# PSUM bank assignment for the early transposes, and the order of the split, transpose and gate steps around them

A Trainium2 kernel in raw Bass, reviewed for correctness before it was run.

## The reference

~~~python
import numpy as np
import jax
import jax.numpy as jnp
def _softmax(x, axis=-1):
    return jax.nn.softmax(x, axis=axis)
def _gelu(x):
    return jax.nn.gelu(x, approximate=True)
def _silu(x):
    return jax.nn.silu(x)
def _sigmoid(x):
    return jax.nn.sigmoid(x)
def _layernorm(x, axis=-1, eps=1e-05):
    m = jnp.mean(x, axis=axis, keepdims=True)
    v = jnp.var(x, axis=axis, keepdims=True)
    return (x - m) / jnp.sqrt(v + eps)
def _scatter_add(tgt, idx, src, axis=0):
    return tgt.at[idx].add(src)
def _segment_sum(src, seg, n):
    return jax.ops.segment_sum(src, seg, n)
kernel_name = 'mk_adaln_ffn_d2_seqx_r8_fbfce9'
def setup_inputs(seed: int=0):
    np.random.seed(seed)
    _w = jnp.asarray
    def _rec_inputs():
        import jax
        import jax.numpy as jnp
        _rk = jax.random.key(seed)
        x = -0.000125 + 0.9999 * jax.random.normal(jax.random.fold_in(_rk, 1), (32, 32, 512), jnp.float32)
        _lenS = 32 - jax.random.randint(jax.random.fold_in(_rk, 7), (32,), 0, max(1, 32 // 4) + 1, jnp.int32)
        _lenS2 = 32 - jax.random.randint(jax.random.fold_in(_rk, 8), (32,), 0, max(1, 32 // 4) + 1, jnp.int32)
        itok_B_3_7 = jax.random.randint(jax.random.fold_in(_rk, 11), (32,), 3, 8, jnp.int32)
        itok_B_0_7 = jax.random.randint(jax.random.fold_in(_rk, 12), (32,), 0, 8, jnp.int32)
        return (x, itok_B_3_7, itok_B_0_7)
    x, itok_B_3_7, itok_B_0_7 = _rec_inputs()
    def _L0_cond_setup():
        import jax, jax.numpy as jnp
        import numpy as np
        RANK = 16
        ALPHA = 16.0
        SCALING = ALPHA / RANK
        N_ADAPTERS = 8
        IN_F = 512
        OUT_F = 512
        BATCH = 4
        SEQ = 256
        key = jax.random.key(seed)
        kx, ka, kb, ki = jax.random.split(key, 4)
        x = jax.random.normal(kx, (BATCH, SEQ, IN_F), dtype=jnp.float32)
        A = jax.random.normal(ka, (N_ADAPTERS, OUT_F, RANK), dtype=jnp.float32) * 0.02
        B = jax.random.normal(kb, (N_ADAPTERS, RANK, IN_F), dtype=jnp.float32) * 0.02
        adapter_ids = jax.random.randint(ki, (BATCH,), 0, N_ADAPTERS, dtype=jnp.int32)
        return {'x': x, 'A': A, 'B': B, 'adapter_ids': adapter_ids}
    _L0_cond_all = _L0_cond_setup()
    _L0_cond_in = {k: v for k, v in _L0_cond_all.items() if k in ('A', 'B')}
    del _L0_cond_all
    def _L0_ffn_setup():
        import jax, jax.numpy as jnp
        import numpy as np
        R = 16
        NUM_EXPERTS = 8
        TOP_K = 2
        LORA_ALPHA = 32
        SCALING = LORA_ALPHA / R
        key = jax.random.key(seed)
        ks = jax.random.split(key, 6)
        d_in, d_out = (512, 512)
        x = jax.random.normal(ks[0], (4, 256, d_in), dtype=jnp.float32)
        W_base = jax.random.normal(ks[1], (d_out, d_in), dtype=jnp.float32) * 0.02
        b_base = jax.random.normal(ks[2], (d_out,), dtype=jnp.float32) * 0.02
        W_router = jax.random.normal(ks[3], (NUM_EXPERTS, d_in), dtype=jnp.float32) * 0.01
        A = jax.random.normal(ks[4], (NUM_EXPERTS, R, d_in), dtype=jnp.float32) * 0.02
        B = jax.random.normal(ks[5], (NUM_EXPERTS, d_out, R), dtype=jnp.float32) * 0.02
        return {'x': x, 'W_base': W_base, 'b_base': b_base, 'W_router': W_router, 'A': A, 'B': B}
    _L0_ffn_all = _L0_ffn_setup()
    _L0_ffn_in = {k: v for k, v in _L0_ffn_all.items() if k in ('W_base', 'b_base', 'W_router', 'A', 'B')}
    del _L0_ffn_all
    def _L1_cond_setup():
        import jax, jax.numpy as jnp
        import numpy as np
        TOP_K = 2
        LANG_BIAS = 5.0
        SCALING = 32.0 / 16.0
        LANGUAGE_PAD_ID = -1
        key = jax.random.key(seed)
        ks = jax.random.split(key, 6)
        B, T, D, O, E, R = (4, 256, 512, 512, 8, 16)
        x = jax.random.normal(ks[0], (B, T, D), dtype=jnp.float32)
        language_ids = jax.random.randint(ks[1], (B,), 0, E).astype(jnp.int64)
        W = jax.random.normal(ks[2], (O, D), dtype=jnp.float32) * (1.0 / np.sqrt(D))
        Wr = jax.random.normal(ks[3], (E, D), dtype=jnp.float32) * (1.0 / np.sqrt(D))
        A = jax.random.normal(ks[4], (E, R, D), dtype=jnp.float32) * (1.0 / np.sqrt(D))
        Bm = jax.random.normal(ks[5], (O, R), dtype=jnp.float32) * 0.0
        Bm = jnp.broadcast_to(Bm, (E, O, R)) + jax.random.normal(ks[5], (E, O, R), dtype=jnp.float32) * 0.02
        return {'x': x, 'language_ids': language_ids, 'W': W, 'Wr': Wr, 'A': A, 'B': Bm}
    _L1_cond_all = _L1_cond_setup()
    _L1_cond_in = {k: v for k, v in _L1_cond_all.items() if k in ('W', 'Wr', 'A', 'B')}
    del _L1_cond_all
    def _L1_ffn_setup():
        import jax, jax.numpy as jnp
        import numpy as np
        LORA_R = 16
        SCALE = 16.0 / np.sqrt(16.0)
        NUM_EXPERTS = 4
        TOP_K = 2
        IN_F = 512
        OUT_F = 512
        key = jax.random.key(seed)
        k_x, k_a, k_b, k_r = jax.random.split(key, 4)
        x = jax.random.normal(k_x, (2, 256, IN_F), dtype=jnp.float32)
        A = jax.random.normal(k_a, (NUM_EXPERTS, LORA_R, IN_F), dtype=jnp.float32) * (1.0 / np.sqrt(IN_F))
        B = jax.random.normal(k_b, (NUM_EXPERTS, OUT_F, LORA_R), dtype=jnp.float32) * 0.02
        Wr = jax.random.normal(k_r, (NUM_EXPERTS, IN_F), dtype=jnp.float32) * 0.02
        return {'x': x, 'A': A, 'B': B, 'Wr': Wr}
    _L1_ffn_all = _L1_ffn_setup()
    _L1_ffn_in = {k: v for k, v in _L1_ffn_all.items() if k in ('A', 'B', 'Wr')}
    del _L1_ffn_all
    return {'x': x, 'itok_B_3_7': itok_B_3_7, 'itok_B_0_7': itok_B_0_7, 'L0_cond_A': _L0_cond_in['A'], 'L0_cond_B': _L0_cond_in['B'], 'L0_ffn_W_base': _L0_ffn_in['W_base'], 'L0_ffn_b_base': _L0_ffn_in['b_base'], 'L0_ffn_W_router': _L0_ffn_in['W_router'], 'L0_ffn_A': _L0_ffn_in['A'], 'L0_ffn_B': _L0_ffn_in['B'], 'L1_cond_W': _L1_cond_in['W'], 'L1_cond_Wr': _L1_cond_in['Wr'], 'L1_cond_A': _L1_cond_in['A'], 'L1_cond_B': _L1_cond_in['B'], 'L1_ffn_A': _L1_ffn_in['A'], 'L1_ffn_B': _L1_ffn_in['B'], 'L1_ffn_Wr': _L1_ffn_in['Wr']}
def reference(x, itok_B_3_7, itok_B_0_7, L0_cond_A, L0_cond_B, L0_ffn_W_base, L0_ffn_b_base, L0_ffn_W_router, L0_ffn_A, L0_ffn_B, L1_cond_W, L1_cond_Wr, L1_cond_A, L1_cond_B, L1_ffn_A, L1_ffn_B, L1_ffn_Wr):
    import jax
    import jax.numpy as jnp
    def _L0_cond_ref(x, A, B, adapter_ids):
        import jax, jax.numpy as jnp
        import numpy as np
        RANK = 16
        ALPHA = 16.0
        SCALING = ALPHA / RANK
        N_ADAPTERS = 8
        IN_F = 512
        OUT_F = 512
        BATCH = 4
        SEQ = 256
        B_sel = B[adapter_ids]
        A_sel = A[adapter_ids]
        Bx = jnp.einsum('bni,bri->bnr', x, B_sel)
        out = jnp.einsum('bnr,bor->bno', Bx, A_sel)
        return out * SCALING
    def _L0_ffn_ref(x, W_base, b_base, W_router, A, B):
        import jax, jax.numpy as jnp
        import numpy as np
        R = 16
        NUM_EXPERTS = 8
        TOP_K = 2
        LORA_ALPHA = 32
        SCALING = LORA_ALPHA / R
        orig_shape = x.shape
        d_in = x.shape[-1]
        x_flat = x.reshape(-1, d_in)
        logits = x_flat @ W_router.T
        probs = jax.nn.softmax(logits, axis=-1)
        topk_probs, topk_idx = jax.lax.top_k(probs, TOP_K)
        topk_probs = topk_probs / jnp.sum(topk_probs, axis=-1, keepdims=True)
        onehot = jax.nn.one_hot(topk_idx, NUM_EXPERTS, dtype=x.dtype)
        combine = jnp.einsum('nk,nke->ne', topk_probs, onehot)
        h = jnp.einsum('nd,erd->ner', x_flat, A)
        hw = h * combine[:, :, None]
        expert_out = jnp.einsum('ner,eor->no', hw, B) * SCALING
        base_out = x_flat @ W_base.T + b_base
        out = base_out + expert_out
        return out.reshape(*orig_shape[:-1], W_base.shape[0])
    def _L1_cond_ref(x, language_ids, W, Wr, A, B):
        import jax, jax.numpy as jnp
        import numpy as np
        TOP_K = 2
        LANG_BIAS = 5.0
        SCALING = 32.0 / 16.0
        LANGUAGE_PAD_ID = -1
        base = jnp.einsum('btd,od->bto', x, W)
        E = Wr.shape[0]
        logits = jnp.einsum('btd,ed->bte', x.astype(jnp.float32), Wr.astype(jnp.float32))
        expert_targets = language_ids
        valid = expert_targets >= 0
        tgt = jnp.where(valid, expert_targets, 0)
        bias = jax.nn.one_hot(tgt, E, dtype=logits.dtype) * LANG_BIAS
        bias = jnp.where(valid[:, None], bias, 0.0)
        logits = logits + bias[:, None, :]
        topw, topi = jax.lax.top_k(logits, TOP_K)
        weights = jax.nn.softmax(topw, axis=-1)
        gates = jnp.sum(jax.nn.one_hot(topi, E, dtype=weights.dtype) * weights[..., None], axis=-2)
        gates = gates.astype(x.dtype)
        h = jnp.einsum('btd,erd->bter', x, A)
        lora_out = jnp.einsum('bter,bte,eor->bto', h, gates, B)
        return base + SCALING * lora_out
    def _L1_ffn_ref(x, A, B, Wr):
        import jax, jax.numpy as jnp
        import numpy as np
        LORA_R = 16
        SCALE = 16.0 / np.sqrt(16.0)
        NUM_EXPERTS = 4
        TOP_K = 2
        IN_F = 512
        OUT_F = 512
        orig_shape = x.shape
        flat = x.reshape(-1, orig_shape[-1])
        logits = flat @ Wr.T
        topk_vals, topk_idx = jax.lax.top_k(logits, TOP_K)
        T = flat.shape[0]
        neg_inf = jnp.finfo(logits.dtype).min
        sparse = jnp.full_like(logits, neg_inf)
        rows = jnp.arange(T)[:, None]
        sparse = sparse.at[rows, topk_idx].set(topk_vals)
        gates = jax.nn.softmax(sparse, axis=-1)
        mid = jnp.einsum('tf,erf->ter', flat, A)
        all_deltas = jnp.einsum('ter,eor->teo', mid, B) * SCALE
        delta = jnp.sum(gates[:, :, None] * all_deltas, axis=1)
        return delta.reshape(*orig_shape[:-1], -1)
    x = x + _L0_ffn_ref(_L0_cond_ref(x, L0_cond_A, L0_cond_B, itok_B_3_7), L0_ffn_W_base, L0_ffn_b_base, L0_ffn_W_router, L0_ffn_A, L0_ffn_B)
    x = x + _L1_ffn_ref(_L1_cond_ref(x, itok_B_0_7, L1_cond_W, L1_cond_Wr, L1_cond_A, L1_cond_B), L1_ffn_A, L1_ffn_B, L1_ffn_Wr)
    return x
_drawn_inputs = setup_inputs
def setup_inputs(seed=0):
    import zlib
    import numpy as np
    out = dict(_drawn_inputs(seed))
    spreads = {}
    factors = {'L0_ffn_W_router': 8.0, 'L0_ffn_A': 7.113, 'L0_ffn_B': 8.0, 'L1_cond_Wr': 3.156}
    for name, (base, spread) in spreads.items():
        noise = np.random.default_rng([zlib.crc32(name.encode()), seed]).standard_normal(out[name].shape)
        drawn = base * np.exp(spread * noise) if base else spread * noise
        out[name] = jnp.asarray(drawn.astype(out[name].dtype))
    for name, factor in factors.items():
        out[name] = (out[name] * factor).astype(out[name].dtype)
    return out
~~~

## The kernel before

This version passed the check below.

~~~python
from contextlib import ExitStack
import concourse.bass as bass
from concourse import mybir
P = 128
F32 = mybir.dt.float32
I32 = mybir.dt.int32
F32R = mybir.dt.float32r
BF16 = mybir.dt.bfloat16
ALU = mybir.AluOpType
ACT = mybir.ActivationFunctionType
AX_X = mybir.AxisListType.X
L0_SCALE = 32.0 / 16.0
L1_SCALE = 32.0 / 16.0
FFN_SCALE = 16.0 / 16.0 ** 0.5
LANG_BIAS = 5.0
TOP_K = 2.0
LEAST = 2.0 ** -126
def adaln_ffn_two_layers(nc, x, ids0, ids1, c0A, c0B, f0W, f0b, f0Wr, f0A, f0B, c1W, c1Wr, c1A, c1B, f1A, f1B, f1Wr, out):
    NB, S, D = x.shape
    N = NB * S
    TILES = N // P
    HALF = TILES // 2
    C = D // P
    E, R = c0B.shape[0], c0B.shape[1]
    ER = E * R
    E4 = f1A.shape[0]
    ER4 = E4 * R
    NPP = ER4 + E4
    N0 = ER + E
    NQ = ER + E + NPP
    TPB = 2
    GROUPS = [range(0, 4), range(4, 6), range(6, 8)]
    HALVES = [range(0, HALF), range(HALF, TILES)]
    assert ER == P and 2 * ER4 == P and D == 4 * P and TPB * NQ <= 512 and TILES == 8
    WARM = [8, 3, 0]
    FILLS = [["c0B", "x1", "x3", "small", "x5", "a0", "f1B", "b0", "b1", "b2", "m2"],
             ["x0", "x2", "f0A", "x4", "x7", "c1A", "a1", "m0", "m1"],
             ["fW0"], ["fW1"], ["fW2", "x6"], ["fW3", "f0B"]]
    COPIED = ["f0A", "small", "f0B", "c1A", "f1B", "b0", "b1", "b2"]
    SPLITS = ["c0B", "x0", "x1", "x2", "x3", "c0A", "fW0", "fW1", "fW2", "fW3", "H0", "M1", "x4", "x5", "x6", "x7", "f0B", "a0", "H1", "f1B", "a1", "m0",
              "m1", "m2"]
    with ExitStack() as ctx:
        def sb(name, shape, dt=F32):
            return ctx.enter_context(nc.sbuf_tensor(name, shape, dt))
        def bank(name):
            return ctx.enter_context(nc.psum_tensor(name, [P, 512], F32))
        def sem(name):
            return ctx.enter_context(nc.semaphore(name))
        def pair(name, shape):
            return sb(name + "_hi", shape, F32R), sb(name + "_lo", shape, F32R)
        x_sb = sb("x_sb", [P, TILES, D])
        c0B_sb = sb("c0B_sb", [P, D])
        c0A_sb = sb("c0A_sb", [P, E, C, R])
        f0W_sb = sb("f0W_sb", [P, C, D])
        f0A_sb = sb("f0A_sb", [P, D])
        f0Wr_sb = sb("f0Wr_sb", [E, D])
        f0b_sb = sb("f0b_sb", [C, P])
        f0B_sb = sb("f0B_sb", [P, E, C, R])
        c1W_sb = sb("c1W_sb", [P, C, D])
        c1Wr_sb = sb("c1Wr_sb", [E, D])
        c1A_sb = sb("c1A_sb", [P, D])
        c1B_sb = sb("c1B_sb", [P, E, C, R])
        pp_sb = sb("pp_sb", [NPP, D])
        f1B_sb = sb("f1B_sb", [P, E4, C, R])
        ids0_i = sb("ids0_i", [P, NB], I32)
        ids1_i = sb("ids1_i", [NB, 1], I32)
        c0A_er = sb("c0A_er", [P, C, E, R])
        f0B_er = sb("f0B_er", [P, C, E, R])
        c1B_er = sb("c1B_er", [P, C, E, R])
        f1B_er = sb("f1B_er", [P, C, E4, R])
        ident = sb("ident", [P, P])
        batch_of_token = sb("batch_of_token", [P, NB, S], BF16)
        part_i = sb("part_i", [P, 1], I32)
        part_f = sb("part_f", [P, 1])
        expert_i = sb("expert_i", [P, E], I32)
        expert_f = sb("expert_f", [P, E])
        at_least = sb("at_least", [P, E, E])
        ids0_f = sb("ids0_f", [P, NB])
        ids1_f = sb("ids1_f", [NB, 1])
        below = sb("below", [P, NB])
        mask0 = sb("mask0", [P, NB])
        lang_bias = sb("lang_bias", [P, E], BF16)
        c0BT = pair("c0BT", [P, C, ER])
        c0A_split = pair("c0A", [P, C, E, R])
        f0WT = pair("f0WT", [P, C, D])
        f0T_narrow = sb("f0T_narrow", [P, C, N0])
        M1 = pair("M1", [P, D])
        M1_narrow = sb("M1_narrow", [P, N0])
        f0BT = pair("f0BT", [P, D])
        bcol = sb("bcol", [P, C])
        ppT = sb("ppT", [P, C, NPP])
        Q = sb("Q", [P, C, NQ])
        c1BP = sb("c1BP", [P, NPP])
        f1BT_hi2 = sb("f1BT_hi2", [P, D], F32R)
        f1BT_lo = sb("f1BT_lo", [ER4, D], F32R)
        BT_full = sb("BT_full", [P, D])
        xT = sb("xT", [P, C, N])
        xTs = pair("xTs", [P, C, N])
        H_full = sb("H_full", [P, N])
        H = pair("H", [P, N])
        logits = sb("logits", [P, 2, HALF, E])
        top = sb("top", [P, 2, HALF])
        shifted = sb("shifted", [P, 2, HALF, E])
        expd = sb("expd", [P, 2, HALF, E])
        ahead = sb("ahead", [P, 2, HALF, E, E])
        before = sb("before", [P, 2, HALF, E, E], BF16)
        rank = sb("rank", [P, 2, HALF, E])
        picked = sb("picked", [P, 2, HALF, E])
        total = sb("total", [P, 2, HALF])
        inv = sb("inv", [P, 2, HALF])
        gated = sb("gated", [P, TILES, ER])
        gatedT = pair("gatedT", [P, N])
        gatedT1 = sb("gatedT1", [P, N])
        mixedT = sb("mixedT", [P, N], F32R)
        out_sb = sb("out_sb", [P, TILES, D])
        wide = [bank("w0"), bank("w1")]
        cbank = [bank(f"c{i}") for i in range(TILES // TPB)]
        tbank = [bank("t0"), bank("t1"), *cbank]
        ld = {k: sem("ld_" + k) for k in ("c0B", "x01", "x23", "xh1", "c0A", "f0W", "f0A", "small", "router", "ids",
                                          "f0B", "c1W", "c1A", "c1B", "f1B", "pp")}
        filled = [sem(f"filled{k}") for k in range(len(FILLS))]
        emptied = [sem(f"emptied{k}") for k in range(len(FILLS))]
        hi_ready = sem("hi_ready")
        lo_ready = sem("lo_ready")
        consts_made = sem("consts_made")
        repacked = sem("repacked")
        pool_step = sem("pool_step")
        setup_step = sem("setup_step")
        lang_ready = sem("lang_ready")
        h0_done = sem("h0_done")
        H_ready = sem("H_ready")
        m1_wide_done = sem("m1_wide_done")
        m1_narrow_done = sem("m1_narrow_done")
        log0_done = sem("log0_done")
        narrow_ready = sem("narrow_ready")
        qp_done = sem("qp_done")
        qp_ready = sem("qp_ready")
        bp_done = sem("bp_done")
        bp_ready = sem("bp_ready")
        xT_ready = sem("xT_ready")
        shifted_ready = sem("shifted_ready")
        exp_ready = sem("exp_ready")
        gated_ready = sem("gated_ready")
        x1T_done = sem("x1T_done")
        x1T_ready = sem("x1T_ready")
        log1_done = sem("log1_done")
        mid_done = sem("mid_done")
        y_done = sem("y_done")
        y_out = sem("y_out")
        tile6_out = sem("tile6_out")
        stored = sem("stored")
        dve_step = sem("dve_step")
        x_tok = x.rearrange("b s d -> (b s) d").rearrange("(i p) d -> p i d", p=P)
        out_tok = out.rearrange("b s d -> (b s) d").rearrange("(i p) d -> p i d", p=P)
        def er_rows(w):
            return w.rearrange("e r d -> (e r) d")
        def four_rows(w):
            return w.rearrange("e (p j) r -> p e (j r)", j=C)
        def o4(ap):
            return ap.rearrange("q (p j) -> q j p", j=C)
        def fill_bank(name):
            return next(k for k, fills in enumerate(FILLS) if name in fills)
        def fill_count(name):
            return FILLS[fill_bank(name)].index(name) + 1
        def copied_count(name):
            return sum(k in COPIED for k in FILLS[fill_bank(name)][:fill_count(name)])
        def split_count(name):
            return SPLITS.index(name) + 1
        def cols(ap, n, at=0):
            return ap[:, at:at + C * n].rearrange("p (c n) -> p c n", n=n)
        def tokens(tiles):
            return slice(tiles[0] * P, (tiles[-1] + 1) * P)
        def er(w, j):
            return w[:, j, :, :].rearrange("p e r -> p (e r)")
        def x1T_bank(h, j):
            return [cbank[2 * h], cbank[2 * h + 1], wide[0], wide[1]][j]
        def y_bank(i):
            return [*wide, *cbank[0:3], *wide, cbank[0]][i]
        WR_AT, B_AT, PP_AT = C * E, 2 * C * E, 2 * C * E + C
        block = ctx.enter_context(nc.Block())
        @block.sync
        def _(sp):
            sp.dma_start(c0B_sb[:, :], er_rows(c0B)).then_inc(ld["c0B"], 16)
            sp.dma_start(x_sb[:, 0:2, :], x_tok[:, 0:2, :]).then_inc(ld["x01"], 16)
            sp.dma_start(x_sb[:, 2:4, :], x_tok[:, 2:4, :]).then_inc(ld["x23"], 16)
            sp.dma_start(f0W_sb[:, :, :], f0W.rearrange("(k p) d -> p k d", p=P)).then_inc(ld["f0W"], 16)
            sp.dma_start(f0A_sb[:, :], er_rows(f0A)).then_inc(ld["f0A"], 16)
            sp.dma_start(c0A_sb[:, :, :, :].rearrange("p e j r -> p e (j r)"), four_rows(c0A)).then_inc(ld["c0A"], 16)
            sp.dma_start(c1Wr_sb[:, :], c1Wr).then_inc(ld["small"], 16)
            sp.dma_start(f0b_sb[:, :], f0b.rearrange("(c p) -> c p", p=P)).then_inc(ld["small"], 16)
            sp.dma_start(pp_sb[0:ER4, :], er_rows(f1A)).then_inc(ld["pp"], 16)
            sp.dma_start(pp_sb[ER4:NPP, :], f1Wr).then_inc(ld["pp"], 16)
            sp.dma_start(x_sb[:, HALF:TILES, :], x_tok[:, HALF:TILES, :]).then_inc(ld["xh1"], 16)
            sp.dma_start(f0B_sb[:, :, :, :].rearrange("p e j r -> p e (j r)"), four_rows(f0B)).then_inc(ld["f0B"], 16)
            sp.dma_start(c1A_sb[:, :], er_rows(c1A)).then_inc(ld["c1A"], 16)
            sp.dma_start(c1W_sb[:, :, :], c1W.rearrange("(p j) d -> p j d", j=C)).then_inc(ld["c1W"], 16)
            sp.dma_start(c1B_sb[:, :, :, :].rearrange("p e j r -> p e (j r)"), four_rows(c1B)).then_inc(ld["c1B"], 16)
            sp.dma_start(f1B_sb[:, :, :, :].rearrange("p e j r -> p e (j r)"), four_rows(f1B)).then_inc(ld["f1B"], 16)
            for i in range(TILES):
                if i == 6:
                    sp.wait_ge(tile6_out, 1)
                else:
                    sp.wait_ge(y_out, i + 1 if i < 6 else i)
                sp.dma_start(out_tok[:, i, :], out_sb[:, i, :]).then_inc(stored, 16)
            sp.wait_ge(stored, 16 * TILES)
        @block.gpsimd
        def _(pool):
            nc.gpsimd.memset(ident[:, :], 0.0).then_inc(pool_step, 1)
            pool.wait_ge(pool_step, 1)
            nc.gpsimd.affine_select(out=ident[:, :], in_=ident[:, :], compare_op=ALU.not_equal, fill=1.0, base=0,
                                    pattern=[[-1, P]], channel_multiplier=1).then_inc(consts_made, 1)
            nc.gpsimd.iota(part_i[:, :], pattern=[[0, 1]], base=0, channel_multiplier=1).then_inc(consts_made, 1)
            nc.gpsimd.iota(expert_i[:, :], pattern=[[1, E]], base=0, channel_multiplier=0).then_inc(consts_made, 1)
            nc.gpsimd.memset(at_least[:, :, :], 0.0).then_inc(pool_step, 1)
            pool.wait_ge(pool_step, 2)
            nc.gpsimd.affine_select(out=at_least[:, :, :], in_=at_least[:, :, :], compare_op=ALU.is_gt, fill=LEAST,
                                    base=0, pattern=[[1, E], [-1, E]], channel_multiplier=0).then_inc(consts_made, 1)
            def repack(k, src, dst):
                pool.wait_ge(ld[k], 16)
                nc.gpsimd.tensor_copy(dst[:, :, :, :], src[:, :, :, :].rearrange("p e j r -> p j e r")).then_inc(repacked, 1)
            def x_full(i):
                s = slice(i * P, (i + 1) * P)
                pool.wait_ge(lo_ready, split_count(f"x{i}"))
                nc.gpsimd.tensor_tensor(xT[:, :, s], xTs[0][:, :, s].bitcast(F32), xTs[1][:, :, s].bitcast(F32),
                                        ALU.add).then_inc(xT_ready, 1)
            repack("c0A", c0A_sb, c0A_er)
            for i in range(HALF):
                x_full(i)
            nc.gpsimd.memset(batch_of_token[:, :, :], 0.0).then_inc(pool_step, 1)
            pool.wait_ge(pool_step, 3)
            nc.gpsimd.affine_select(out=batch_of_token[:, :, :], in_=batch_of_token[:, :, :], compare_op=ALU.not_equal,
                                    fill=1.0, base=0, pattern=[[-1, NB], [0, S]],
                                    channel_multiplier=1).then_inc(consts_made, 1)
            repack("f0B", f0B_sb, f0B_er)
            repack("c1B", c1B_sb, c1B_er)
            repack("f1B", f1B_sb, f1B_er)
            for i in range(HALF, TILES):
                x_full(i)
        @block.scalar
        def _(act):
            act.dma_start(ids0_i[:, :], ids0.rearrange("(a b) -> a b", a=1).to_broadcast([P, NB])).then_inc(ld["ids"], 16)
            act.dma_start(ids1_i[:, :], ids1.rearrange("(b a) -> b a", a=1)).then_inc(ld["ids"], 16)
            act.dma_start(f0Wr_sb[:, :], f0Wr).then_inc(ld["router"], 16)
            exps_done = [0]
            def exps(e, tiles):
                slot = 0 if e == E else 1
                exps_done[0] += 1
                act.wait_ge(shifted_ready, exps_done[0])
                n = len(tiles)
                nc.scalar.activation(expd[:, slot, 0:n, 0:e], shifted[:, slot, 0:n, 0:e],
                                     ACT.Exp).then_inc(exp_ready, 1)
            def take(name):
                act.wait_ge(filled[fill_bank(name)], fill_count(name))
                return tbank[fill_bank(name)]
            def free(name, ins):
                ins.then_inc(emptied[fill_bank(name)], 1)
            def x_tile(i):
                t = take(f"x{i}")
                nc.scalar.copy(xTs[0][:, :, i * P:(i + 1) * P], cols(t, P)).then_inc(hi_ready, 1)
            def H_half(h):
                s = tokens(HALVES[h])
                act.wait_ge(H_ready, h + 1)
                nc.scalar.copy(H[0][:, s], H_full[:, s]).then_inc(hi_ready, 1)
            def gated_T(name, tiles):
                t = take(name)
                nc.scalar.copy(gatedT[0][:, tokens(tiles)], t[:, 0:len(tiles) * P]).then_inc(hi_ready, 1)
            def mixed_T(name, tiles):
                t = take(name)
                nc.scalar.copy(mixedT[0:ER4, tokens(tiles)], t[0:ER4, 0:len(tiles) * P]).then_inc(hi_ready, 1)
            def gated_T1(name, tiles):
                t = take(name)
                free(name, nc.scalar.copy(gatedT1[:, tokens(tiles)], t[:, 0:len(tiles) * P]))
            def emit(i):
                act.wait_ge(y_done, i + 1)
                nc.scalar.copy(out_sb[:, i, :], y_bank(i)[:, :]).then_inc(y_out, 1)
            t = take("c0B")
            nc.scalar.copy(c0BT[0][:, :, :], cols(t, ER)).then_inc(hi_ready, 1)
            for i in range(HALF):
                x_tile(i)
            act.wait_ge(ld["c0A"], 16)
            nc.scalar.copy(c0A_split[0][:, :, :, :], c0A_sb[:, :, :, :].rearrange("p e j r -> p j e r")).then_inc(hi_ready, 1)
            for j in range(C):
                t = take(f"fW{j}")
                nc.scalar.copy(f0WT[0][:, j, :], t[:, :]).then_inc(hi_ready, 1)
            H_half(0)
            t = take("small")
            nc.scalar.copy(f0T_narrow[:, :, ER:N0], cols(t, E))
            nc.scalar.copy(bcol[:, :], t[:, B_AT:PP_AT])
            nc.scalar.copy(ppT[:, :, :], cols(t, NPP, PP_AT))
            free("small", nc.scalar.copy(Q[:, :, ER:ER + E], cols(t, E, WR_AT)))
            act.wait_ge(m1_wide_done, 1)
            nc.scalar.copy(M1[0][:, :], wide[1][:, :]).then_inc(hi_ready, 1)
            act.wait_ge(m1_narrow_done, 1)
            nc.scalar.copy(M1_narrow[:, :], cbank[3][:, 0:N0]).then_inc(narrow_ready, 1)
            x_tile(4)
            x_tile(5)
            exps(E, HALVES[0])
            x_tile(6)
            x_tile(7)
            t = take("f0B")
            free("f0B", nc.scalar.activation(o4(BT_full[:, :]), cols(t, P), ACT.Copy, scale=L0_SCALE))
            act.wait_ge(emptied[fill_bank("f0B")], copied_count("f0B"))
            nc.scalar.copy(f0BT[0][:, :], BT_full[:, :]).then_inc(hi_ready, 1)
            act.wait_ge(qp_done, 1)
            nc.scalar.copy(Q[:, :, ER + E:NQ], cols(wide[1], NPP)).then_inc(qp_ready, 1)
            gated_T("a0", HALVES[0])
            H_half(1)
            t = take("c1A")
            free("c1A", nc.scalar.copy(Q[:, :, 0:ER], cols(t, ER)))
            act.wait_ge(lo_ready, split_count("f0B"))
            t = take("f1B")
            free("f1B", nc.scalar.activation(o4(BT_full[0:ER4, :]), cols(t[0:ER4, :], P), ACT.Copy, scale=FFN_SCALE))
            act.wait_ge(emptied[fill_bank("f1B")], copied_count("f1B"))
            nc.scalar.copy(f1BT_hi2[ER4:P, :], BT_full[0:ER4, :])
            nc.scalar.copy(f1BT_hi2[0:ER4, :], BT_full[0:ER4, :]).then_inc(hi_ready, 1)
            act.wait_ge(bp_done, 1)
            nc.scalar.activation(c1BP[:, :], wide[0][:, 0:NPP], ACT.Copy, scale=L1_SCALE).then_inc(bp_ready, 1)
            exps(E, HALVES[1])
            gated_T("a1", HALVES[1])
            exps(E, GROUPS[0])
            gated_T1("b0", GROUPS[0])
            exps(E4, GROUPS[0])
            exps(E, GROUPS[1])
            gated_T1("b1", GROUPS[1])
            exps(E, GROUPS[2])
            mixed_T("m0", GROUPS[0])
            exps(E4, GROUPS[1])
            gated_T1("b2", GROUPS[2])
            mixed_T("m1", GROUPS[1])
            exps(E4, GROUPS[2])
            for i in range(4):
                emit(i)
            mixed_T("m2", GROUPS[2])
            emit(4)
            emit(5)
            emit(7)
        @block.vector
        def _(dve):
            steps = [0]
            gates_done = [0]
            def count(ins):
                steps[0] += 1
                ins.then_inc(dve_step, 1)
                return steps[0]
            def take(name):
                dve.wait_ge(filled[fill_bank(name)], fill_count(name))
                return tbank[fill_bank(name)]
            def free(name, ins):
                ins.then_inc(emptied[fill_bank(name)], 1)
            def low(name, lo, full, hi):
                dve.wait_ge(hi_ready, split_count(name))
                return nc.vector.tensor_tensor(lo, full, hi.bitcast(F32), ALU.subtract).then_inc(lo_ready, 1)
            def low_T(name, lo, hi, n, rows=P):
                t = tbank[fill_bank(name)]
                low(name, lo, cols(t[0:rows, :], n) if len(lo.shape) == 3 else t[0:rows, 0:n], hi)
            def x_tile(i):
                s = slice(i * P, (i + 1) * P)
                low_T(f"x{i}", xTs[1][:, :, s], xTs[0][:, :, s], P)
            def H_half(h):
                s = tokens(HALVES[h])
                nb = NB // 2
                dve.wait_ge(h0_done, h + 1)
                m = mask0[:, h * nb:(h + 1) * nb].unsqueeze(2).to_broadcast([P, nb, S])
                nc.vector.tensor_tensor(H_full[:, s].rearrange("p (b s) -> p b s", s=S),
                                        wide[0][:, :].rearrange("p (b s) -> p b s", s=S), m, ALU.mult).then_inc(H_ready, 1)
            def H_low(h):
                s = tokens(HALVES[h])
                low(f"H{h}", H[1][:, s], H_full[:, s], H[0][:, s])
            def interleave(*jobs):
                jobs = list(jobs)
                while jobs:
                    jobs = [job for job in jobs if next(job, "over") != "over"]
            def gate(slot, tiles, e, w, log_at, h_at):
                n = len(tiles)
                lg = logits[:, slot, 0:n, 0:e]
                ah = ahead[:, slot, 0:n, 0:e, 0:e]
                bf = before[:, slot, 0:n, 0:e, 0:e]
                sh = shifted[:, slot, 0:n, 0:e]
                ex = expd[:, slot, 0:n, 0:e]
                pk = picked[:, slot, 0:n, 0:e]
                tot = total[:, slot, 0:n]
                banks = [(k, cbank[tiles[k] // TPB][:, 0:TPB * w].rearrange("p (t n) -> p t n", n=w))
                         for k in range(0, n, TPB)]
                for k, b in banks:
                    at = count(nc.vector.tensor_copy(lg[:, k:k + TPB, :], b[:, :, log_at:log_at + e]))
                yield
                dve.wait_ge(dve_step, at)
                topped = count(nc.vector.tensor_reduce(top[:, slot, 0:n], lg, axis=AX_X, op=ALU.max))
                at = count(nc.vector.tensor_tensor(ah, lg.unsqueeze(2).to_broadcast([P, n, e, e]),
                                                   lg.unsqueeze(3).to_broadcast([P, n, e, e]), ALU.subtract))
                dve.wait_ge(dve_step, topped)
                nc.vector.tensor_tensor(sh, lg, top[:, slot, 0:n].unsqueeze(2).to_broadcast([P, n, e]),
                                        ALU.subtract).then_inc(shifted_ready, 1)
                yield
                dve.wait_ge(dve_step, at)
                at = count(nc.vector.tensor_tensor(bf, ah, at_least[:, 0:e, 0:e].unsqueeze(1).to_broadcast([P, n, e, e]),
                                                   ALU.is_ge))
                yield
                dve.wait_ge(dve_step, at)
                at = count(nc.vector.tensor_reduce(rank[:, slot, 0:n, 0:e], bf, axis=AX_X, op=ALU.add))
                yield
                gates_done[0] += 1
                dve.wait_ge(exp_ready, gates_done[0])
                dve.wait_ge(dve_step, at)
                at = count(nc.vector.scalar_tensor_tensor(out=pk, in0=rank[:, slot, 0:n, 0:e], scalar=TOP_K, in1=ex,
                                                          op0=ALU.is_lt, op1=ALU.mult))
                yield
                dve.wait_ge(dve_step, at)
                at = count(nc.vector.reduce_sum(tot, pk, axis=AX_X))
                yield
                dve.wait_ge(dve_step, at)
                at = count(nc.vector.reciprocal(inv[:, slot, 0:n], tot))
                yield
                dve.wait_ge(dve_step, at)
                for k in range(n):
                    b = banks[k // TPB][1]
                    last = nc.vector.scalar_tensor_tensor(
                        out=gated[:, tiles[k], 0:e * R].rearrange("p (e r) -> p e r", r=R),
                        in0=pk[:, k, :].unsqueeze(2).to_broadcast([P, e, R]), scalar=inv[:, slot, k:k + 1],
                        in1=b[:, k % TPB, h_at:h_at + e * R].rearrange("p (e r) -> p e r", r=R),
                        op0=ALU.mult, op1=ALU.mult)
                last.then_inc(gated_ready, 1)
            def x1T_half(h):
                s = tokens(HALVES[h])
                dve.wait_ge(xT_ready, HALF * (h + 1))
                for j in range(C):
                    dve.wait_ge(x1T_done, h * C + j + 1)
                    nc.vector.scalar_tensor_tensor(out=xT[:, j, s], in0=x1T_bank(h, j)[:, :], scalar=bcol[:, j:j + 1],
                                                   in1=xT[:, j, s], op0=ALU.add, op1=ALU.add).then_inc(x1T_ready, 1)
                    yield
            def gated_low(name, tiles):
                s = tokens(tiles)
                low_T(name, gatedT[1][:, s], gatedT[0][:, s], len(tiles) * P)
            def mixed_low(name, tiles):
                s = tokens(tiles)
                low_T(name, mixedT[ER4:P, s], mixedT[0:ER4, s], len(tiles) * P, ER4)
            def gate0(h):
                dve.wait_ge(log0_done, h + 1)
                yield from gate(0, HALVES[h], E, N0, ER, 0)
            def gate1(g):
                dve.wait_ge(log1_done, g + 1)
                yield from gate(0, GROUPS[g], E, NQ, ER, 0)
            def gate2(g):
                dve.wait_ge(mid_done, g + 1)
                yield from gate(1, GROUPS[g], E4, NQ, ER + E + ER4, ER + E)
            nc.vector.memset(lang_bias[:, :], 0.0).then_inc(setup_step, 1)
            dve.wait_ge(consts_made, 3)
            nc.vector.tensor_copy(part_f[:, :], part_i[:, :]).then_inc(setup_step, 1)
            nc.vector.tensor_copy(expert_f[:, :], expert_i[:, :]).then_inc(setup_step, 1)
            low_T("c0B", c0BT[1][:, :, :], c0BT[0][:, :, :], ER)
            for i in range(HALF):
                x_tile(i)
            dve.wait_ge(ld["ids"], 32)
            nc.vector.tensor_copy(ids0_f[:, :], ids0_i[:, :]).then_inc(setup_step, 1)
            nc.vector.tensor_copy(ids1_f[:, :], ids1_i[:, :]).then_inc(setup_step, 1)
            dve.wait_ge(setup_step, 5)
            nc.vector.tensor_scalar(mask0[:, :], ids0_f[:, :], -float(R), part_f[:, 0:1], ALU.mult,
                                    ALU.add).then_inc(setup_step, 1)
            nc.vector.tensor_scalar(lang_bias[0:NB, :], expert_f[0:NB, :], ids1_f[:, 0:1], LANG_BIAS, ALU.is_equal,
                                    ALU.mult).then_inc(lang_ready, 1)
            dve.wait_ge(setup_step, 6)
            nc.vector.tensor_single_scalar(below[:, :], mask0[:, :], float(R) - 0.5, op=ALU.is_lt).then_inc(setup_step, 1)
            dve.wait_ge(setup_step, 7)
            nc.vector.scalar_tensor_tensor(out=mask0[:, :], in0=mask0[:, :], scalar=-0.5, in1=below[:, :], op0=ALU.is_gt,
                                           op1=ALU.mult).then_inc(setup_step, 1)
            dve.wait_ge(setup_step, 8)
            low("c0A", c0A_split[1][:, :, :, :], c0A_sb[:, :, :, :].rearrange("p e j r -> p j e r"), c0A_split[0][:, :, :, :])
            H_half(0)
            for j in range(C):
                low_T(f"fW{j}", f0WT[1][:, j, :], f0WT[0][:, j, :], D)
            H_low(0)
            t = take("f0A")
            free("f0A", nc.vector.tensor_copy(f0T_narrow[:, :, 0:ER], cols(t, ER)))
            low("M1", M1[1][:, :], wide[1][:, :], M1[0][:, :])
            x_tile(4)
            x_tile(5)
            dve.wait_ge(consts_made, 4)
            interleave(gate0(0))
            x_tile(6)
            x_tile(7)
            low("f0B", f0BT[1][:, :], BT_full[:, :], f0BT[0][:, :])
            gated_low("a0", HALVES[0])
            H_half(1)
            H_low(1)
            low("f1B", f1BT_lo[:, :], BT_full[0:ER4, :], f1BT_hi2[0:ER4, :])
            interleave(x1T_half(0), gate0(1))
            gated_low("a1", HALVES[1])
            interleave(gate1(0))
            interleave(x1T_half(1))
            interleave(gate2(0))
            interleave(gate1(1))
            second = gate1(2)
            for _ in range(3):
                next(second)
            interleave(second, gate2(1))
            mixed_low("m0", GROUPS[0])
            interleave(gate2(2))
            mixed_low("m1", GROUPS[1])
            mixed_low("m2", GROUPS[2])
            dve.wait_ge(y_done, 7)
            nc.vector.tensor_copy(out_sb[:, 6, :], y_bank(6)[:, :]).then_inc(tile6_out, 1)
        @block.tensor
        def _(pe):
            def fill(name):
                k, n = fill_bank(name), fill_count(name)
                if n > 1:
                    before = FILLS[k][n - 2]
                    if before in COPIED:
                        pe.wait_ge(emptied[k], copied_count(before))
                    else:
                        pe.wait_ge(lo_ready, split_count(before))
                return tbank[fill_bank(name)]
            def done(name, ins):
                ins.then_inc(filled[fill_bank(name)], 1)
            def transposes(dst, n, src):
                for c in range(n):
                    s = src(c)
                    k, m = s.shape
                    last = nc.tensor.transpose(dst[0:m, c * k:(c + 1) * k], s, ident[0:k, 0:k])
                return last
            def split_matmul(dst, a, b, start, stop, skip=False):
                nc.tensor.matmul(dst, a[0], b[1], start=start, stop=False, skip_group_check=skip)
                nc.tensor.matmul(dst, a[0], b[0], start=False, stop=False, skip_group_check=skip)
                return nc.tensor.matmul(dst, a[1], b[0], start=False, stop=stop, skip_group_check=skip)
            def part(p, *idx):
                return p[0][idx], p[1][idx]
            def x_tile(i):
                n = f"x{i}"
                done(n, transposes(fill(n), C, lambda c: x_sb[:, i, c * P:(c + 1) * P]))
            def h0(h, tiles):
                pe.wait_ge(lo_ready, split_count(f"x{tiles[-1]}"))
                at = (tiles[0] - HALVES[h][0]) * P
                for c in range(C):
                    last = split_matmul(wide[0][:, at:at + len(tiles) * P], part(c0BT, slice(None), c),
                                        part(xTs, slice(None), c, tokens(tiles)), c == 0, c == C - 1, True)
                if tiles[-1] == HALVES[h][-1]:
                    last.then_inc(h0_done, 1)
            def warm(n):
                for _ in range(n):
                    nc.tensor.transpose(wide[1][:, 0:P], ident[:, :], ident[:, :])
            def log0(h):
                pe.wait_ge(H_ready, h + 1)
                for i in HALVES[h]:
                    o = (i % TPB) * N0
                    last = nc.tensor.matmul(cbank[i // TPB][:, o:o + N0], H_full[:, i * P:(i + 1) * P], M1_narrow[:, :],
                                            start=True, stop=True, skip_group_check=True)
                last.then_inc(log0_done, 1)
            def gated_T(name, n, tiles, rows=ER):
                pe.wait_ge(gated_ready, n)
                done(name, transposes(fill(name), len(tiles), lambda k: gated[:, tiles[k], 0:rows]))
            def x1T(h, chunks):
                s = tokens(HALVES[h])
                pe.wait_ge(lo_ready, split_count(f"a{h}"))
                for j in chunks:
                    b = x1T_bank(h, j)[:, :]
                    w = slice(j * P, (j + 1) * P)
                    split_matmul(b, part(M1, slice(None), w), part(H, slice(None), s), True, False)
                    split_matmul(b, part(f0BT, slice(None), w), part(gatedT, slice(None), s), False, True).then_inc(x1T_done, 1)
            def log1_part(tiles, chunks):
                for c in chunks:
                    pe.wait_ge(x1T_ready, tiles[0] // HALF * C + max(c + 1, 2 if len(tiles) > TPB or tiles[0] % HALF else 1))
                    for i in tiles:
                        o = (i % TPB) * NQ
                        nc.tensor.matmul(cbank[i // TPB][:, o:o + NQ], xT[:, c, i * P:(i + 1) * P], Q[:, c, :],
                                         start=(c == 0 and i % TPB == 0), stop=False, skip_group_check=True)
            def log1_bias(tiles):
                for i in tiles:
                    o = (i % TPB) * NQ + ER
                    last = nc.tensor.matmul(cbank[i // TPB][:, o:o + E],
                                            batch_of_token[:, i * (P // S):(i + 1) * (P // S), :].rearrange("p b s -> p (b s)"),
                                            lang_bias[:, :], start=False, stop=True, skip_group_check=True)
                last.then_inc(log1_done, 1)
            def mid(g):
                pe.wait_ge(emptied[fill_bank(f"b{g}")], copied_count(f"b{g}"))
                for i in GROUPS[g]:
                    o = (i % TPB) * NQ + ER + E
                    last = nc.tensor.matmul(cbank[i // TPB][:, o:o + NPP], gatedT1[:, i * P:(i + 1) * P], c1BP[:, :],
                                            start=False, stop=True, skip_group_check=True)
                last.then_inc(mid_done, 1)
            def y_back(tiles):
                for i in tiles:
                    if i > 4:
                        pe.wait_ge(y_out, i - 4)
                    for c in range(C):
                        nc.tensor.matmul(y_bank(i)[:, c * P:(c + 1) * P], xT[:, c, i * P:(i + 1) * P], ident[:, :],
                                         is_transpose=True, start=(c == 0), stop=False, skip_group_check=True)
            def y(g, tiles):
                pe.wait_ge(lo_ready, split_count(f"m{g}"))
                for i in tiles:
                    b = y_bank(i)
                    s = slice(i * P, (i + 1) * P)
                    nc.tensor.matmul(b[:, :], mixedT[:, s], f1BT_hi2[:, :], start=False, stop=False, skip_group_check=True)
                    nc.tensor.matmul(b[:, :], mixedT[0:ER4, s], f1BT_lo[:, :], start=False, stop=True,
                                     skip_group_check=True).then_inc(y_done, 1)
            pe.wait_ge(consts_made, 1)
            warm(WARM[0])
            pe.wait_ge(ld["c0B"], 16)
            done("c0B", transposes(fill("c0B"), C, lambda c: c0B_sb[:, c * P:(c + 1) * P]))
            for i in range(HALF):
                if i % 2 == 0:
                    warm(WARM[1 + i // 2])
                    pe.wait_ge(ld[f"x{i}{i + 1}"], 16)
                x_tile(i)
            h0(0, range(0, TPB))
            h0(0, range(TPB, HALF))
            pe.wait_ge(ld["f0W"], 16)
            for j in range(C):
                n = f"fW{j}"
                done(n, transposes(fill(n), C, lambda k: o4(f0W_sb[:, k, :])[:, j, :]))
            pe.wait_ge(ld["f0A"], 16)
            done("f0A", transposes(fill("f0A"), C, lambda j: o4(f0A_sb[:, :])[:, j, :]))
            pe.wait_ge(ld["router"], 16)
            pe.wait_ge(ld["small"], 32)
            pe.wait_ge(ld["pp"], 32)
            b = fill("small")
            transposes(b, C, lambda j: o4(f0Wr_sb[:, :])[:, j, :])
            transposes(b[:, WR_AT:B_AT], C, lambda c: c1Wr_sb[:, c * P:(c + 1) * P])
            nc.tensor.transpose(b[:, B_AT:PP_AT], f0b_sb[:, :], ident[0:C, 0:C])
            done("small", transposes(b[:, PP_AT:PP_AT + C * NPP], C, lambda j: o4(pp_sb[:, :])[:, j, :]))
            for j in range(C):
                pe.wait_ge(lo_ready, split_count(f"fW{j}"))
                last = split_matmul(wide[1][:, :], (er(c0A_split[0], j), er(c0A_split[1], j)), part(f0WT, slice(None), j),
                                    j == 0, j == C - 1)
            last.then_inc(m1_wide_done, 1)
            pe.wait_ge(repacked, 1)
            for n in ("f0A", "small"):
                pe.wait_ge(emptied[fill_bank(n)], copied_count(n))
            for j in range(C):
                last = nc.tensor.matmul(cbank[3][:, 0:N0], er(c0A_er, j), f0T_narrow[:, j, :], start=(j == 0), stop=(j == C - 1))
            last.then_inc(m1_narrow_done, 1)
            pe.wait_ge(ld["xh1"], 16)
            x_tile(4)
            x_tile(5)
            pe.wait_ge(narrow_ready, 1)
            log0(0)
            x_tile(6)
            x_tile(7)
            pe.wait_ge(ld["c1W"], 16)
            pe.wait_ge(lo_ready, split_count("M1"))
            for c in range(C):
                for j in range(C):
                    last = nc.tensor.matmul(wide[1][:, c * NPP:(c + 1) * NPP], c1W_sb[:, j, c * P:(c + 1) * P], ppT[:, j, :],
                                            start=(j == 0), stop=(j == C - 1), skip_group_check=True)
            last.then_inc(qp_done, 1)
            gated_T("a0", 1, HALVES[0])
            pe.wait_ge(repacked, 2)
            done("f0B", transposes(fill("f0B"), C, lambda j: er(f0B_er, j)))
            h0(1, HALVES[1])
            pe.wait_ge(ld["c1A"], 16)
            done("c1A", transposes(fill("c1A"), C, lambda c: c1A_sb[:, c * P:(c + 1) * P]))
            pe.wait_ge(repacked, 4)
            done("f1B", transposes(fill("f1B"), C, lambda j: er(f1B_er, j)))
            log0(1)
            for j in range(C):
                last = nc.tensor.matmul(wide[0][:, 0:NPP], er(c1B_er, j), ppT[:, j, :], start=(j == 0), stop=(j == C - 1))
            last.then_inc(bp_done, 1)
            x1T(0, [0, 1])
            pe.wait_ge(qp_ready, 1)
            pe.wait_ge(bp_ready, 1)
            x1T(0, [2, 3])
            log1_part(GROUPS[0], [0, 1, 2])
            gated_T("a1", 2, HALVES[1])
            log1_part(GROUPS[0], [3])
            pe.wait_ge(consts_made, 5)
            pe.wait_ge(lang_ready, 1)
            log1_bias(GROUPS[0])
            x1T(1, [0, 1, 2])
            gated_T("b0", 3, GROUPS[0])
            x1T(1, [3])
            mid(0)
            log1_part(GROUPS[1], range(C))
            log1_bias(GROUPS[1])
            log1_part(GROUPS[2], range(C))
            log1_bias(GROUPS[2])
            gated_T("b1", 5, GROUPS[1])
            gated_T("m0", 4, GROUPS[0], ER4)
            mid(1)
            y_back(range(4))
            gated_T("b2", 6, GROUPS[2])
            mid(2)
            gated_T("m1", 7, GROUPS[1], ER4)
            y(0, range(4))
            y_back(GROUPS[1])
            gated_T("m2", 8, GROUPS[2], ER4)
            y_back(GROUPS[2])
            y(1, GROUPS[1])
            y(2, GROUPS[2])
_INS = ['x', 'itok_B_3_7', 'itok_B_0_7', 'L0_cond_A', 'L0_cond_B', 'L0_ffn_W_base', 'L0_ffn_b_base', 'L0_ffn_W_router',
        'L0_ffn_A', 'L0_ffn_B', 'L1_cond_W', 'L1_cond_Wr', 'L1_cond_A', 'L1_cond_B', 'L1_ffn_A', 'L1_ffn_B', 'L1_ffn_Wr']
_OUTS = [((32, 32, 512), 'float32')]
def kernel(**inputs):
    import numpy as _np
    import concourse.bacc as _bacc
    from concourse import mybir as _mybir
    from concourse.bass_utils import run_bass_kernel_spmd as _run
    nc = _bacc.Bacc("TRN2", target_bir_lowering=False, num_devices=1)
    arrays, args = {}, []
    for name in _INS:
        a = _np.ascontiguousarray(inputs[name])
        arrays[f"in_{name}_dram"] = a
        args.append(nc.dram_tensor(f"in_{name}_dram", a.shape, _mybir.dt.from_np(a.dtype), kind="ExternalInput").ap())
    for i, (shape, dtype) in enumerate(_OUTS):
        dt = _mybir.dt.from_np(_np.dtype(dtype))
        args.append(nc.dram_tensor(f"out_{i}_dram", shape, dt, kind="ExternalOutput").ap())
    adaln_ffn_two_layers(nc, *args)
    r = _run(nc, [arrays], core_ids=[0])
    got = tuple(r.results[0][f"out_{i}_dram"] for i in range(len(_OUTS)))
    return got[0]
~~~

## The change

The change shortens the start of the kernel by spreading the first x transposes over four PSUM banks, so the tensor engine waits less for each bank to be split into its high and low parts. The first base-weight chunk is transposed between the two halves of the first rank projection and split before c0A, whose load arrives later. The splits of x tiles 6 and 7 are interleaved with the first routing gate on the vector engine. The f0B transposes move ahead of the gated transposes, so the tensor engine has work while the gate finishes.

~~~diff
--- before.py
+++ after.py
@@ -32,13 +32,13 @@
     GROUPS = [range(0, 4), range(4, 6), range(6, 8)]
     HALVES = [range(0, HALF), range(HALF, TILES)]
     assert ER == P and 2 * ER4 == P and D == 4 * P and TPB * NQ <= 512 and TILES == 8
     WARM = [8, 3, 0]
-    FILLS = [["c0B", "x1", "x3", "small", "x5", "a0", "f1B", "b0", "b1", "b2", "m2"],
-             ["x0", "x2", "f0A", "x4", "x7", "c1A", "a1", "m0", "m1"],
-             ["fW0"], ["fW1"], ["fW2", "x6"], ["fW3", "f0B"]]
+    FILLS = [["c0B", "x3", "small", "x5", "a0", "f1B", "b0", "b1", "b2", "m2"],
+             ["x0", "f0A", "x4", "x7", "c1A", "a1", "m0", "m1"],
+             ["x1", "fW0"], ["x2", "fW1"], ["fW2", "x6"], ["fW3", "f0B"]]
     COPIED = ["f0A", "small", "f0B", "c1A", "f1B", "b0", "b1", "b2"]
-    SPLITS = ["c0B", "x0", "x1", "x2", "x3", "c0A", "fW0", "fW1", "fW2", "fW3", "H0", "M1", "x4", "x5", "x6", "x7", "f0B", "a0", "H1", "f1B", "a1", "m0",
+    SPLITS = ["c0B", "x0", "x1", "x2", "x3", "fW0", "c0A", "fW1", "fW2", "fW3", "H0", "M1", "x4", "x5", "x6", "x7", "f0B", "a0", "H1", "f1B", "a1", "m0",
               "m1", "m2"]
     with ExitStack() as ctx:
         def sb(name, shape, dt=F32):
             return ctx.enter_context(nc.sbuf_tensor(name, shape, dt))
@@ -256,8 +256,11 @@
                 ins.then_inc(emptied[fill_bank(name)], 1)
             def x_tile(i):
                 t = take(f"x{i}")
                 nc.scalar.copy(xTs[0][:, :, i * P:(i + 1) * P], cols(t, P)).then_inc(hi_ready, 1)
+            def f0W_chunk(j):
+                t = take(f"fW{j}")
+                nc.scalar.copy(f0WT[0][:, j, :], t[:, :]).then_inc(hi_ready, 1)
             def H_half(h):
                 s = tokens(HALVES[h])
                 act.wait_ge(H_ready, h + 1)
                 nc.scalar.copy(H[0][:, s], H_full[:, s]).then_inc(hi_ready, 1)
@@ -276,13 +279,13 @@
             t = take("c0B")
             nc.scalar.copy(c0BT[0][:, :, :], cols(t, ER)).then_inc(hi_ready, 1)
             for i in range(HALF):
                 x_tile(i)
+            f0W_chunk(0)
             act.wait_ge(ld["c0A"], 16)
             nc.scalar.copy(c0A_split[0][:, :, :, :], c0A_sb[:, :, :, :].rearrange("p e j r -> p j e r")).then_inc(hi_ready, 1)
-            for j in range(C):
-                t = take(f"fW{j}")
-                nc.scalar.copy(f0WT[0][:, j, :], t[:, :]).then_inc(hi_ready, 1)
+            for j in range(1, C):
+                f0W_chunk(j)
             H_half(0)
             t = take("small")
             nc.scalar.copy(f0T_narrow[:, :, ER:N0], cols(t, E))
             nc.scalar.copy(bcol[:, :], t[:, B_AT:PP_AT])
@@ -355,8 +358,15 @@
                 low(name, lo, cols(t[0:rows, :], n) if len(lo.shape) == 3 else t[0:rows, 0:n], hi)
             def x_tile(i):
                 s = slice(i * P, (i + 1) * P)
                 low_T(f"x{i}", xTs[1][:, :, s], xTs[0][:, :, s], P)
+            def x_tiles(*tiles):
+                for i in tiles:
+                    yield
+                    yield
+                    x_tile(i)
+            def f0W_low(j):
+                low_T(f"fW{j}", f0WT[1][:, j, :], f0WT[0][:, j, :], D)
             def H_half(h):
                 s = tokens(HALVES[h])
                 nb = NB // 2
                 dve.wait_ge(h0_done, h + 1)
@@ -449,8 +459,9 @@
             nc.vector.tensor_copy(expert_f[:, :], expert_i[:, :]).then_inc(setup_step, 1)
             low_T("c0B", c0BT[1][:, :, :], c0BT[0][:, :, :], ER)
             for i in range(HALF):
                 x_tile(i)
+            f0W_low(0)
             dve.wait_ge(ld["ids"], 32)
             nc.vector.tensor_copy(ids0_f[:, :], ids0_i[:, :]).then_inc(setup_step, 1)
             nc.vector.tensor_copy(ids1_f[:, :], ids1_i[:, :]).then_inc(setup_step, 1)
             dve.wait_ge(setup_step, 5)
@@ -465,20 +476,18 @@
                                            op1=ALU.mult).then_inc(setup_step, 1)
             dve.wait_ge(setup_step, 8)
             low("c0A", c0A_split[1][:, :, :, :], c0A_sb[:, :, :, :].rearrange("p e j r -> p j e r"), c0A_split[0][:, :, :, :])
             H_half(0)
-            for j in range(C):
-                low_T(f"fW{j}", f0WT[1][:, j, :], f0WT[0][:, j, :], D)
+            for j in range(1, C):
+                f0W_low(j)
             H_low(0)
             t = take("f0A")
             free("f0A", nc.vector.tensor_copy(f0T_narrow[:, :, 0:ER], cols(t, ER)))
             low("M1", M1[1][:, :], wide[1][:, :], M1[0][:, :])
             x_tile(4)
             x_tile(5)
             dve.wait_ge(consts_made, 4)
-            interleave(gate0(0))
-            x_tile(6)
-            x_tile(7)
+            interleave(gate0(0), x_tiles(6, 7))
             low("f0B", f0BT[1][:, :], BT_full[:, :], f0BT[0][:, :])
             gated_low("a0", HALVES[0])
             H_half(1)
             H_low(1)
@@ -526,8 +535,11 @@
                 return p[0][idx], p[1][idx]
             def x_tile(i):
                 n = f"x{i}"
                 done(n, transposes(fill(n), C, lambda c: x_sb[:, i, c * P:(c + 1) * P]))
+            def f0W_T(j):
+                n = f"fW{j}"
+                done(n, transposes(fill(n), C, lambda k: o4(f0W_sb[:, k, :])[:, j, :]))
             def h0(h, tiles):
                 pe.wait_ge(lo_ready, split_count(f"x{tiles[-1]}"))
                 at = (tiles[0] - HALVES[h][0]) * P
                 for c in range(C):
@@ -601,13 +613,13 @@
                     warm(WARM[1 + i // 2])
                     pe.wait_ge(ld[f"x{i}{i + 1}"], 16)
                 x_tile(i)
             h0(0, range(0, TPB))
+            pe.wait_ge(ld["f0W"], 16)
+            f0W_T(0)
             h0(0, range(TPB, HALF))
-            pe.wait_ge(ld["f0W"], 16)
-            for j in range(C):
-                n = f"fW{j}"
-                done(n, transposes(fill(n), C, lambda k: o4(f0W_sb[:, k, :])[:, j, :]))
+            for j in range(1, C):
+                f0W_T(j)
             pe.wait_ge(ld["f0A"], 16)
             done("f0A", transposes(fill("f0A"), C, lambda j: o4(f0A_sb[:, :])[:, j, :]))
             pe.wait_ge(ld["router"], 16)
             pe.wait_ge(ld["small"], 32)
@@ -641,11 +653,11 @@
                 for j in range(C):
                     last = nc.tensor.matmul(wide[1][:, c * NPP:(c + 1) * NPP], c1W_sb[:, j, c * P:(c + 1) * P], ppT[:, j, :],
                                             start=(j == 0), stop=(j == C - 1), skip_group_check=True)
             last.then_inc(qp_done, 1)
-            gated_T("a0", 1, HALVES[0])
             pe.wait_ge(repacked, 2)
             done("f0B", transposes(fill("f0B"), C, lambda j: er(f0B_er, j)))
+            gated_T("a0", 1, HALVES[0])
             h0(1, HALVES[1])
             pe.wait_ge(ld["c1A"], 16)
             done("c1A", transposes(fill("c1A"), C, lambda c: c1A_sb[:, c * P:(c + 1) * P]))
             pe.wait_ge(repacked, 4)
~~~

## The check

The check is the build for the chip, then a run in the instruction-level simulator with its race detector on. The run must end, and the outputs must be finite and agree with the reference within bounds. The ways it can end:

A. it passes
B. a data race: two accesses to the same memory (SBUF, PSUM or DRAM) that nothing orders, a PSUM bank conflict among them
C. a semaphore race: a wait that different increments can meet, or an increment or clear that is not ordered with a wait and can change what the wait sees
D. deadlock or hang: instructions wait on each other for ever, whether the build finds the cycle, the simulator stops, or the run times out
E. NaN or inf turns up in an output or on the way
F. wrong values: finite, but they differ from the reference by more than the check allows
G. a read of memory that was never written or still holds another tile's data, or an access out of bounds
H. the build refuses the kernel: no space, an operand or instruction that the hardware rules do not allow, or a check of the builder such as low-precision accumulation
I. the chip stops the program with an error

## The review, before the run

**Fill order per bank.** The tensor engine's program order was compared with each `FILLS` list.
- Bank 0 runs c0B, x3, small, x5, a0, f1B, b0, b1, b2, m2.
- Bank 1 runs x0, f0A, x4, x7, c1A, a1, m0, m1.
- Banks 2 to 5 run x1/fW0, x2/fW1, fW2/x6 and fW3/f0B.

All match, so the `filled` counts are right. For example, `take("fW0")` waits for `filled[2] >= 2`.

**Bank reuse.**
- x3 waits for `lo_ready >= 1`, fW0 for 3 (x1), fW1 for 4 (x2), f0A for 2 (x0) and small for 5 (x3).
- x4 and x5 wait on `emptied` 1 in their banks. x7 waits for `lo_ready >= 13` and a0 for 14.
- The low split runs after the scalar engine's read of the same bank, so each wait covers both readers. Safe.
- `log0(0)` overwrites c0 and c1 after the M1 loop has waited for fW3 at 10. Safe.

**Split order.** The `hi_ready` sequence on the scalar engine and the `lo_ready` sequence on the vector engine both follow the new `SPLITS`: c0B 1, x0 to x3 2–5, fW0 6, c0A 7, fW1 8, fW2 9, fW3 10, H0 11, M1 12, x4 to x7 13–16. One engine increments each semaphore.

**Interleaved gate.** `x_tiles` yields twice before each tile, so x6 is split in round 3 and x7 in round 5. The scalar engine's `exps(E, HALVES[0])` precedes its x6 copy and needs `shifted_ready`, which the gate issues in round 2. There is no cycle, and the order x6, x7, f0B is kept.

**f0B before a0.** f0B goes into c3. Its earlier narrow product has been drained, because the tensor engine waited for `narrow_ready`. `log0(1)` writes c3 later, after the f1B fill waited for a0's low split, which follows f0B's. Safe.

**h0 halves.** fW0 goes to c0 between the two pieces in `wide[0]`. The first piece is complete before the second piece's `start`. Safe.

**Least trusted place: the M1 wide product.** The loop is unchanged:

`pe.wait_ge(lo_ready, split_count(f"fW{j}"))`, then `split_matmul(wide[1][:, :], (er(c0A_split[0], j), er(c0A_split[1], j)), ...)`.

It has no wait of its own for c0A. Before the change c0A was split 6 and fW0 split 7, so waiting for fW0 also covered c0A. Now fW0 is 6 and c0A is 7. At j = 0 the wait is `lo_ready >= 6`, which proves only that `f0W_low(0)` is done.

After that, the vector engine still has the ids conversions, the mask steps and `low("c0A", ...)` to run. The scalar engine's c0A copy comes after `f0W_chunk(0)` and also waits for `ld["c0A"]`.

No earlier wait on the tensor engine reaches 7:
- The second h0 piece waits for 5, fW1 for 4, f0A for 2 and small for 5. fW2 and fW3 wait for nothing.
- The load waits are for c0B, x01, x23, f0W, f0A, router, small and pp, never c0A. Issuing c0A earlier on the same queue would not order its split anyway.
- `repacked` is awaited only after this loop, and it covers `c0A_er`, a different buffer.

So all three matmuls at j = 0 read `c0A_split[0]` or `c0A_split[1]` unordered against the scalar and vector writes. From j = 1 the wait is 8, which covers c0A.

In simulated time the tensor engine probably arrives late enough to read good data, since it first does the remaining weight and small transposes and waits for pp. A detector that works on ordering should still report it. If the read really came early, it would meet unwritten memory.

**Shapes and numerics.** The helper functions wrap the same operands as before, and the arithmetic is unchanged.

Chances: A 10%, B 80%, C 2%, D 2%, E 1%, F 1%, G 3%, H 1%, I 0%.

Forecast: B

## The result

The version failed with a data race.

~~~text
RaceCondition: Single-core race (core 0)
READ(c0A_hi) without proper synchronization with prior op WRITE(c0A_hi) which is Activation instruction #10, but this READ is only synchronized with Activation instructions through #9.
Prior Instruction I-146 : ACT TensorCopy wait:S[ld_c0A]>=16 out=[dt.float32r@c0A_hi_set:[[512, 128], [1, 512]]] in=[dt.float32@c0A_sb_set:[[512, 128], [16, 4], [64, 8], [1, 16]]]  update:S[hi_ready]++1
Current Instruction I-615 :  PE Matmult wait:S[lo_ready]>=6 out=[dt.float32@w1_set:[[512, 128], [1, 512]]] in=[dt.float32r@f0WT_lo_set:[[2048, 128], [1, 512]], dt.float32r@c0A_hi_set:[[512, 128], [1, 128]]] start_tensor_calc=True stop_tensor_calc=False tile_size=(128, 128) tile_position=(0, 0) 
~~~

## The repair

A later version passed the same check. Against the failing version:

~~~diff
--- before.py
+++ after.py
@@ -629,6 +629,7 @@
             transposes(b[:, WR_AT:B_AT], C, lambda c: c1Wr_sb[:, c * P:(c + 1) * P])
             nc.tensor.transpose(b[:, B_AT:PP_AT], f0b_sb[:, :], ident[0:C, 0:C])
             done("small", transposes(b[:, PP_AT:PP_AT + C * NPP], C, lambda j: o4(pp_sb[:, :])[:, j, :]))
+            pe.wait_ge(lo_ready, split_count("c0A"))
             for j in range(C):
                 pe.wait_ge(lo_ready, split_count(f"fW{j}"))
                 last = split_matmul(wide[1][:, :], (er(c0A_split[0], j), er(c0A_split[1], j)), part(f0WT, slice(None), j),
~~~

## Why

**The fault.** Version two moved one entry in `SPLITS`. The old order was `"x3", "c0A", "fW0"`, which made c0A split 6 and fW0 split 7. The new order is `"x3", "fW0", "c0A"`, which makes fW0 split 6 and c0A split 7. The scalar and vector programs were reordered to match: `f0W_chunk(0)` now precedes the c0A copy, and `f0W_low(0)` precedes `low("c0A", ...)`.

The M1 loop on the tensor engine was left alone. Each trip does `pe.wait_ge(lo_ready, split_count(f"fW{j}"))` and then a `split_matmul` whose first operand is `(er(c0A_split[0], j), er(c0A_split[1], j))`. It never named c0A in a wait. It was ordered against c0A only because fW0 came later in the same count.

**How the message comes about.** `start_tensor_calc=True` fits only `start=(j == 0)`, so this is the trip j = 0. The operands `c0A_hi` and `f0WT_lo` are `a[0]` and `b[1]`, the first of the three matmuls in `split_matmul`. Its wait is `lo_ready>=6`.

- The sixth `lo_ready` increment is `f0W_low(0)`. That instruction had waited for `hi_ready >= 6`, the scalar copy of fW0.
- The tensor engine is therefore ordered after the scalar engine only as far as that copy. In scalar program order there are three DMA starts, then the copies of c0B, x0, x1, x2, x3 and fW0, nine instructions in all if the waits are not counted. The c0A copy is the tenth. This matches "Activation instruction #10" and "through #9".
- The c0A copy's own `hi_ready` increment is the seventh. Nothing the tensor engine had waited on by then implies it.

The third matmul of the same trip reads `c0A_split[1]`, written by the vector engine's `low("c0A", ...)`, which is the seventh `lo_ready` increment. By the same counts that read is unordered too. The tool printed only the first conflict, so this second one is not shown by a run. Trips j = 1 to 3 wait for 8, 9 and 10, which cover c0A.

**The repair.** One line before the loop, `pe.wait_ge(lo_ready, split_count("c0A"))`, waits for `lo_ready >= 7`. The seventh increment is made by the c0A low split, which itself waited for `hi_ready >= 7`, the c0A high copy. One wait therefore orders both `c0A_split[0]` and `c0A_split[1]` before the first matmul. It is a real dependency that was missing, not a way round the checker.

It adds no cycle. In code order the tensor engine issues `f0W_T(0)` well before this wait. The c0A copy and low split need that transpose, the c0A load, the ids load and the mask steps, but nothing the tensor engine does after the wait. At j = 0 the loop's own wait for 6 becomes redundant.

The new bank lists, the interleaved x splits and the f0B move are all kept by the repaired version, which passed. They have no part in the fault.

**Not settled.** The message shows missing order, not a wrong value. What the output would have been is not shown.

## On a chip

It could do harm on a chip: the Trainium skill's "Trainium Architecture — The Big Picture" says that engines run in parallel and synchronise only through semaphores, so the first M1 matmuls may read `c0A_hi` or `c0A_lo` before they are written and give a wrong M1. Whether it would happen depends on timing, since the tensor engine first does other transposes and load waits; no chip run is shown.

## The review in hindsight

The review was right in both letter and place. The deciding step was to recompute `split_count` for both neighbours of the swap and ask what the unchanged M1 wait still proved: "Before the change c0A was split 6 and fW0 split 7, so waiting for fW0 also covered c0A. Now fW0 is 6 and c0A is 7." It then went through the earlier tensor-engine waits and found none that reached 7, which excluded cover from elsewhere. The tool's `wait:S[lo_ready]>=6` confirms the number.

The review expected conflicts on both halves of c0A. The run names only `c0A_hi`, which is the first one met. Its remark that the tensor engine "probably arrives late enough to read good data" was marked as a guess, and for `c0A_lo` it remains one.

## What to carry to other kernels

When one semaphore counts a list of events that one compute engine completes in a fixed order, as here (DMAs that share a semaphore give no such order), a wait for a later event silently covers every earlier one. If two events in such a list change places, recompute the counts and visit every waiter, including those whose code did not change: list each operand it reads or overwrites and check that some wait reaches that operand's own count. Where a consumer reads two produced buffers, a wait for each by name, as in the repair, follows the list when it is reordered, provided the list still matches the order in which the producer increments.
